# A change to a kernel

A Trainium2 kernel in raw Bass. Each change is traced through the code before it is run; then its result is given, and at the end why.

## The inputs

From the reference program:

~~~python
kernel_name = 'mk_prb_d2_jaxref_r4_2d0a06'
~~~

The reference program's inputs, by name, type and shape:

~~~text
L0_attn_seq_embeddings: float32 [8, 1024, 256]
L0_attn_in_proj_w: float32 [1024, 256]
L0_attn_conv_w: float32 [512, 1, 4]
L0_attn_conv_b: float32 [512]
L0_attn_x_proj_w: float32 [96, 512]
L0_attn_dt_proj_w: float32 [512, 64]
L0_attn_dt_proj_b: float32 [512]
L0_attn_A_log: float32 [512, 16]
L0_attn_D: float32 [512]
L0_attn_out_proj_w: float32 [256, 512]
L0_attn_ffn_w1: float32 [1024, 256]
L0_attn_ffn_b1: float32 [1024]
L0_attn_ffn_w2: float32 [256, 1024]
L0_attn_ffn_b2: float32 [256]
L0_ffn_scores: float32 [1024, 8]
L0_ffn_expert_weights: float32 [1024, 2]
L0_ffn_top_experts: int32 [1024, 2]
L0_ffn_w1: float32 [256, 2048]
L0_ffn_w2: float32 [2048, 256]
L1_attn_qkv_w: float32 [256, 768]
L1_attn_qkv_b: float32 [768]
L1_attn_w1_write: float32 [256, 64]
L1_attn_w2_write: float32 [256, 64]
L1_attn_w1_read: float32 [256, 64]
L1_attn_w2_read: float32 [256, 64]
L1_attn_memv_w: float32 [256, 256]
L1_attn_memv_b: float32 [256]
L1_attn_memg_w: float32 [256, 16]
L1_attn_memg_b: float32 [16]
L1_attn_mem_scale: float32 [16]
L1_attn_out_w: float32 [256, 256]
L1_attn_out_b: float32 [256]
L1_attn_J: float32 [6, 6]
L1_attn_decays: float32 [16]
L1_ffn_W1: float32 [1024, 256]
L1_ffn_b1: float32 [1024]
L1_ffn_W2: float32 [256, 1024]
L1_ffn_b2: float32 [256]
L1_ffn_scale: float32 []
~~~

## The kernel

This version passes the check below. Parts that the changes do not touch are left out, as marked.

~~~python
from contextlib import ExitStack
import concourse.bass as bass
from concourse import mybir
F32 = mybir.dt.float32
F32R = mybir.dt.float32r
BF16 = mybir.dt.bfloat16
ALU = mybir.AluOpType
ACT = mybir.ActivationFunctionType
AX_X = mybir.AxisListType.X
P = 128
B, S, D = 8, 1024, 256
NT = S // P
KD = D // P
HALF = 512
NC = S // HALF
TC = HALF // P
DI, NS, DTR, NCONV = 512, 16, 64, 4
MI = DI // P
FF = 1024
MF = FF // P
ME = 2048 // P
H, DH, NG = 16, 16, 8
VC = 2 * (DH + 1)
VW = 64
SLOTS = 4
NPQ = 21
FCH = 3
FR = 7 * H
EPS = 1e-5
CAP = 30.0
LN_UNITS = [("xt", c, k) for c in range(NC) for k in range(KD)]
WEIGHTS = [("in", KD * 2 * DI), ("xproj", MI * (DTR + 2 * NS)), ("dt", DI), ("oproj", MI * D), ("qk", KD * 2 * D), ("ta", KD * 464), ("tb", KD * 320), ("out", KD * D),
           ("g1", KD * FF), ("g2", MF * D), ("f1", KD * FF), ("f2", MF * D)]
PARAMS = [("convw", MI * NCONV), ("convb", MI), ("dtb", MI), ("alog", MI * NS), ("dskip", MI), ("fb1", MF),
# ... lines 35 to 37 left out
def columns(layout):
    at, out = 0, {}
    for name, n in layout:
        out[name] = (at, at + n)
        at += n
    return out, at
W_AT, W_ALL_COLS = columns(WEIGHTS)
W_COLS = W_AT["f1"][0]
P_AT, P_COLS = columns(PARAMS)
def ring_plan(units):
    plan, owner, count = {}, {}, {"a": 0, "v": 0}
    for n, (name, banks, drainers) in enumerate(units):
        need = {"a": 0, "v": 0}
        for bank in banks:
            for who, k in owner.get(bank, {}).items():
                need[who] = max(need[who], k)
        for who in drainers:
            count[who] += 1
        for bank in banks:
            owner[bank] = {who: count[who] for who in drainers}
        assert name not in plan
        plan[name] = (banks, n + 1, need, dict(owner[banks[0]]))
    return plan
def narrow(names, start=0):
    return [(name, [4 + (start + i) % 4], who) for i, (name, who) in enumerate(names)]
def moe_names():
    out = [(u, "a") for u in LN_UNITS]
    for c in range(NC):
        out += [(("h", c, m), "a") for m in range(ME)]
    return out
def layer0_names():
    out = [(u, "a") for u in LN_UNITS]
    for c in range(NC):
        out += [(("xm", c, m), "a") for m in range(MI)]
        out += [(("res", c, t), "a") for t in range(TC)]
        out += [(("xd", c), "v")]
        out += [(("dl", c, m), "v") for m in range(MI)]
        for n in range(NS):
            out += [(("B", c, n), "a"), (("C", c, n), "v")]
        out += [(("yt", c, m), "a") for m in range(MI)]
        out += [(("m", c, k), "a") for k in range(KD)]
        out += [(("h", c, m), "a") for m in range(MF)]
    return out + [(("mu",), "v"), (("var",), "v")]
def layer1_names():
    out = [(("1",) + u, "a") for u in LN_UNITS]
    for t in range(NT):
        out += [(("pa", t), "av"), (("pb", t), "av")]
    out += [(("lt", c), "a") for c in range(NC)]
    out += [(("jw", c), "a") for c in range(NC)]
    for ch in range(FCH):
        for c in range(NC):
            out += [(("fw", ch, c), "v"), (("fr", ch, c), "v")]
    out += [(("qk", 0, i, c), "av") for i in range(2) for c in range(NC)]
    out += [(("ms",), "v")]
    return out + [(("qk", 1, i, c), "av") for i in range(2) for c in range(NC)]
TILE_ORDER = (0, 7, 1, 6, 2, 5, 3, 4)
LAST_TILE = TILE_ORDER[-1]
# ... lines 95 to 98 left out
    def maxima(i):
        if i < len(sm):
            ev.append(sm[i])
        if 0 < i - ROWS_LAG < len(sm) and (i - ROWS_LAG + 1) % (2 * NT) == 0:
            ev.append(("mt", (i - ROWS_LAG) // (2 * NT)))
# ... lines 104 to 118 left out
def exps_plan():
    plan, at = [], 0
    for u, (_, _, jt) in enumerate(EXPS):
        width = (NT - jt) * P
        if at + width > RING_COLS:
            at = 0
        need = max([n + 1 for n, (a, w, _) in enumerate(plan) if a < at + width and at < a + w], default=0)
        plan.append((at, width, need))
        at += width
    return plan
MAX_LEAD = 24
ROWS_LAG = 2
LO_LAG = 1
PV_LAG = 3
TURN_LAG = 2
EVENTS = attention_events()
EXPS = [e for e in EVENTS if e[0] == "st"]
RING_COLS = 3 * S
EXPS_AT = exps_plan()
LO_POOL = (4, 5, 6, 7)
WIDE = [[4, 5], [6, 7], [0, 1]]
def wide_units():
    who = {"sm": "v", "st": "a", "mt": "av", "ot": "v"}
    units = [e for e in EVENTS if e[0] in who]
    return [(e, WIDE[i % 3], who[e[0]]) for i, e in enumerate(units)]
def tail_names():
    out = [(("zt", k, c), "a") for c in range(NC) for k in range(KD)]
    out += [(("e1", k, c), "v") for k in range(KD) for c in range(NC)]
    out += [(("e2", q), "v") for q in range(MF // 2)]
    for c in range(NC):
        out += [(("g", c, m), "a") for m in range(MF)]
    return out
MOE_PLAN = ring_plan(narrow(moe_names()))
_units = narrow(layer0_names())
_units += narrow(layer1_names(), len(_units))
_units += wide_units()
_units += narrow(tail_names())
ROW_PLAN = ring_plan(_units)
def lo_count(u, who):
    return sum(1 for e in EXPS[:u] if (e[2] in LO_POOL) == (who == "p"))
def build(nc, x_in, w_in, p_in, moe1_in, moe2_in, resid, out):
    ctx = ExitStack()
    with ctx:
        def sb(name, shape, dt=F32, where=ctx):
            return where.enter_context(nc.sbuf_tensor(name, shape, dt))
        def sem(name):
            return ctx.enter_context(nc.semaphore(name))
# ... lines 166 to 174 left out
        pick_r = sb("pick_r", [2 * 2 * NS, 2 * NS], F32R)
        out_bias = sb("out_bias", [P, D])
        ew_sum = sb("ew_sum", [P, NT])
        ln_stats = sb("ln_stats", [P, NT, 6])
        ln_mv = sb("ln_mv", [P, NT, 2])
        ln_std = sb("ln_std", [P, NT])
        ln_rstd = sb("ln_rstd", [P, NT])
        row_stats = sb("row_stats", [P, 4, 6])
        row_mv = sb("row_mv", [P, 2])
        row_q = sb("row_q", [P, 8])
        def weight(name, k=None):
            a, b = W_AT[name]
            v = w_all[:, a:b]
            return v if k is None else v.rearrange("p (k n) -> p k n", k=k)
        def param(name):
            a, b = P_AT[name]
            return p_all[:, a:b]
        ident = param("ident")
# ... lines 193 to 195 left out
        def place(at, *buffers):
            views = []
            for name, shape, *dt in buffers:
                views.append(nc.alloc_sbuf_tensor_at(name, shape, dt[0] if dt else F32, offset=at))
                n = 4
                for extent in shape[1:]:
                    n *= extent
                at += -(-n // 32) * 32
            assert at <= arena_end, (at, arena_end)
            return views + [at]
        w_mlp0, = place(mlp0_at, ("w_mlp0", [P, W_ALL_COLS - W_COLS]))[:-1]
        k_odd, = place(mlp0_at, ("k_odd", [P, SLOTS, S], F32R))[:-1]
        w_up0 = w_mlp0[:, 0:KD * FF].rearrange("p (k n) -> p k n", k=KD)
        w_down0 = w_mlp0[:, KD * FF:].rearrange("p (k n) -> p k n", k=MF)
        moe1, moe2, moe_xn, moe_h, _ = place(
            arena_at, ("moe1", [P, KD, ME * P]), ("moe2", [P, ME, D]), ("moe_xn", [P, NT, D]),
            ("moe_h", [P, 3, HALF]))
        (mix, raw, xm, delta, du, gate, dt_low, bc_parts, b_wide, decay, state, carry, mT, h0, _) = place(
            arena_at, ("mix", [P, NT, D]), ("raw", [P, MI, NCONV - 1 + HALF]), ("xm", [P, MI, HALF]),
            ("delta", [P, MI, HALF]), ("du", [P, MI, HALF]), ("gate", [P, TC, DI]), ("dt_low", [DTR, HALF]),
            ("bc_parts", [4 * NS, HALF], F32R), ("b_wide", [P, 3, HALF]), ("decay", [P, 2, MI, HALF]),
            ("state", [P, 3, MI, HALF]), ("carry", [P, NS, MI]), ("mT", [P, KD, HALF]), ("h0", [P, 3, HALF]))
        yT = xm
        (vals, z, rows, rden, seq, smax, body_at) = place(
            arena_at, ("vals", [P, NT * H * VC + VW], F32R), ("z", [P, NT, D]), ("rows", [P, 2, S], F32R),
            ("rden", [P, NT, 2]), ("seq", [P, NT, 2, DH]), ("smax", [P, NT, H]))
        vals_pad = vals[:, NT * H * VC:]
        vals_by_head = vals[:, 0:NT * H * VC].rearrange("p (t h s d) -> p t h s d", t=NT, h=H, s=2)
# ... lines 224 to 242 left out
        zT, g1, g2, h1, done, _ = place(
            body_at, ("zT", [P, KD, S]), ("g1", [P, KD, FF]), ("g2", [P, MF, D]), ("h1", [P, 3, HALF]),
            ("done", [P, NT // 2, 2, D]))
        ps = ctx.enter_context(nc.psum_tensor("ps", [P, 8, 512], F32))
# ... lines 247 to 249 left out
        def acc_tile(tt):
            return ps[:, tt // 2, (tt % 2) * D:(tt % 2 + 1) * D]
# ... lines 252 to 265 left out
        ring_filled = sem("ring_filled")
        drained_a = sem("drained_a")
        drained_v = sem("drained_v")
# ... lines 269 to 285 left out
        driven = sem("driven")
        scanned = sem("scanned")
        weighed = sem("weighed")
        state_read = sem("state_read")
        y_gated = sem("y_gated")
        h_read = sem("h_read")
        acc_read = sem("acc_read")
        row_sum = sem("row_sum")
        l1_clear = sem("l1_clear")
        rows_in = sem("rows_in")
        outer_done = sem("outer_done")
        lines_read = sem("lines_read")
        lines_sq = sem("lines_sq")
# ... lines 299 to 320 left out
        neg_in = [sem(f"neg_in{g}") for g in range(NG)]
        per_round = [
            x_loaded, mlp0_in, chain_v, chain_a, chain_p, ring_filled, drained_a,
            drained_v, ln_var, ln_sqrt, xn_done, resid_in, pad_zero,
            tap_done, conv_done, silu_done, gate_done, bc_hi, dt_done,
            dl_clamped, dl_log, du_done, skip_done, decay_done, driven,
            scanned, weighed, state_read, y_gated, h_read, acc_read,
            row_sum, l1_clear, rows_in, outer_done, lines_read, lines_sq,
            lines_sqrt, gates_read, lines_done, feat_w_done, feat_r_done, sig_done, k_odd_clear, stacks_clear,
            pt_read, exps_hi_done, exps_lo_v, exps_lo_p, v_summed, vals_hi,
            vals_done, oT_done, seq_done, z_done, out_sum, out_left] + q_in + k_in + neg_in
        def claim(plan, unit):
            banks, _, need, _ = plan[unit]
            if need["a"]:
                nc.tensor.wait_ge(drained_a, need["a"])
            if need["v"]:
                nc.tensor.wait_ge(drained_v, need["v"])
            return ps[:, banks[0]:banks[-1] + 1, :].rearrange("p b n -> p (b n)")
        def full(eng, plan, unit):
            banks, ready, _, _ = plan[unit]
            eng.wait_ge(ring_filled, ready)
            return ps[:, banks[0]:banks[-1] + 1, :].rearrange("p b n -> p (b n)")
        def drained(eng, plan, unit, who):
            eng.wait_ge(drained_a if who == "a" else drained_v, plan[unit][3][who])
        chain = {"v": 0, "a": 0, "p": 0}
        def link(who, ins):
            chain[who] += 1
            signal = {"v": chain_v, "a": chain_a, "p": chain_p}[who]
            ins.then_inc(signal, 1)
            {"v": nc.vector, "a": nc.scalar, "p": nc.gpsimd}[who].wait_ge(signal, chain[who])
        def end_round(eng, n, leader=False):
            chain.update(v=0, a=0, p=0)
            eng.sem_inc(round_done, 1)
            if leader:
                eng.wait_ge(round_done, 5)
                for one in per_round + [round_done]:
                    eng.sem_clear(one)
                eng.sem_inc(round_go, 1)
            else:
                eng.wait_ge(round_go, n)
                eng.sem_inc(round_seen, 1)
        def wide(ap, middle):
            return ap.unsqueeze(1).broadcast_to([ap.shape[0], middle, ap.shape[1]])
        def tokens(t, n=P, shift=1):
            return slice(shift + t * P, shift + t * P + n)
        def products(eng, dst, c6):
            by_q = dst[:, :, :].rearrange("p t (q h) -> p t q h", h=H)
            at = 0
            for p in range(6):
                n = 6 - p
                last = eng.tensor_tensor(by_q[:, :, at:at + n, :],
                                         c6[:, :, :, p].unsqueeze(2).broadcast_to([P, NT, n, H]),
                                         c6[:, :, :, p:6].rearrange("p t h q -> p t q h"), ALU.mult)
                at += n
            return last
# ... lines 376 to 424 left out
                def maxima_rows(g):
                    for who in "av":
                        drained(sp, ROW_PLAN, ("mt", g), who)
                    for row, part in ((48, neg_hi), (49, neg_lo)):
                        sp.dma_start(qs[row:128:64, g % SLOTS, :].bitcast(F32), part.bitcast(F32))\
                          .then_inc(neg_in[g], 16)
# ... lines 431 to 451 left out
        def _(pe):
            mm, tp = nc.tensor.matmul, nc.tensor.transpose
            def normalised_T(plan, prefix, xn, base):
                for unit in LN_UNITS:
                    _, c, k = unit
                    bank = claim(plan, prefix + unit)
                    pe.wait_ge(xn_done, base + TC * (c + 1))
                    for tt in range(TC):
                        last = tp(bank[:, tt * P:(tt + 1) * P], xn[:, TC * c + tt, k * P:(k + 1) * P], ident)
                    last.then_inc(ring_filled, 1)
            def mlp(plan, tag, c, n_hidden, up, src, down, hidden, base, fresh):
                for m in range(n_hidden + 1):
                    if m < n_hidden:
                        bank = claim(plan, (tag, c, m))
                        for k in range(KD):
                            last = mm(bank, up[:, k, m * P:(m + 1) * P], src[k], start=(k == 0), stop=(k == KD - 1))
                        last.then_inc(ring_filled, 1)
                    if m >= 1:
                        j = m - 1
                        drained(pe, plan, (tag, c, j), "a")
                        for tt in range(TC):
                            last = mm(acc_tile(tt), hidden[:, (base + j) % 3, tt * P:(tt + 1) * P], down[:, j, :],
                                      start=(fresh and j == 0 and tt % 2 == 0), stop=(j == n_hidden - 1),
                                      skip_group_check=True)
                        last.then_inc(h_read, 1)
# ... lines 477 to 489 left out
            def layer0(c):
# ... lines 491 to 493 left out
                for m in range(MI):
                    bank = claim(plan, ("xm", c, m))
                    for k in range(KD):
                        last = mm(bank, w[:, k, m * P:(m + 1) * P], xT[:, k, tokens(TC * c, HALF)],
                                  start=(k == 0), stop=(k == KD - 1))
                    last.then_inc(ring_filled, 1)
                for t in range(TC):
                    bank = claim(plan, ("res", c, t))
                    for k in range(KD):
                        last = mm(bank, xT[:, k, tokens(TC * c + t)], w[:, k, DI:2 * DI],
                                  start=(k == 0), stop=(k == KD - 1))
                    last.then_inc(ring_filled, 1)
                w = weight("xproj", MI)
                bank = claim(plan, ("xd", c))
                for m in range(MI):
                    pe.wait_ge(silu_done, MI * c + m + 1)
                    last = mm(bank[0:DTR + 2 * NS, :], w[:, m, :], xm[:, m, :], start=(m == 0), stop=(m == MI - 1))
                last.then_inc(ring_filled, 1)
                w = weight("dt")
                for m in range(MI):
                    bank = claim(plan, ("dl", c, m))
                    pe.wait_ge(dt_done, c + 1)
                    mm(bank, w[0:DTR, m * P:(m + 1) * P], dt_low[:, :], start=True, stop=True)\
                        .then_inc(ring_filled, 1)
                def spread(n):
                    for name, col in (("B", n), ("C", NS + n)):
                        bank = claim(plan, (name, c, n))
                        mm(bank, pick_r[:, col:col + 1].broadcast_to([4 * NS, P]), bc_parts[:, :],
                           start=True, stop=True).then_inc(ring_filled, 1)
                def add_y(u):
                    for d in range(MI):
                        for t in range(TC):
                            last = mm(y_acc[:, t, d * P:(d + 1) * P],
                                      state[:, (c * (NS + 1) + u) % 3, d, t * P:(t + 1) * P], ident,
                                      is_transpose=True, start=(u == 0 and d == 0), stop=(u == NS),
                                      skip_group_check=True)
                    last.then_inc(state_read, 1)
                drained(pe, plan, ("xd", c), "v")
                spread(0)
                spread(1)
                if c:
                    pe.wait_ge(acc_read, 2 * c)
                    pe.wait_ge(y_gated, TC * c)
                pe.wait_ge(skip_done, c + 1)
                add_y(0)
                for n in range(NS):
                    if n + 2 < NS:
                        spread(n + 2)
                    pe.wait_ge(weighed, c * NS + n + 1)
                    add_y(n + 1)
                for d in range(MI):
                    bank = claim(plan, ("yt", c, d))
                    for t in range(TC):
                        if d == 0:
                            pe.wait_ge(y_gated, TC * c + t + 1)
                        last = tp(bank[:, t * P:(t + 1) * P], gate[:, t, d * P:(d + 1) * P], ident)
                    last.then_inc(ring_filled, 1)
                w = weight("oproj", MI)
                drained(pe, plan, ("yt", c, MI - 1), "a")
                for k in range(KD):
                    bank = claim(plan, ("m", c, k))
                    for d in range(MI):
                        last = mm(bank, w[:, d, k * P:(k + 1) * P], yT[:, d, :], start=(d == 0), stop=(d == MI - 1))
                    last.then_inc(ring_filled, 1)
                drained(pe, plan, ("m", c, KD - 1), "a")
                for tt in range(TC):
                    for k in range(KD):
                        mm(acc_tile(tt)[:, k * P:(k + 1) * P], mT[:, k, tt * P:(tt + 1) * P], ident,
                           is_transpose=True, start=(tt % 2 == 0 and k == 0), stop=False, skip_group_check=True)
                mlp(plan, "h", c, MF, w_up0, [mT[:, k, :] for k in range(KD)], w_down0, h0,
                    MF * c, False)
            def attention():
                plan = ROW_PLAN
                u = 0
                for e in EVENTS:
                    kind, h = e[0], e[1]
                    g = h // 2
                    if kind == "sm":
                        it = e[2]
                        both = claim(plan, e)
                        if it == 0 and h % 2 == 0:
                            pe.wait_ge(q_in[g], 96 if g < SLOTS else 128)
                            pe.wait_ge(k_in[g], 96)
                        width = (it + 1) * P
# ... lines 578 to 637 left out
            def layer1():
# ... lines 639 to 681 left out
                def project(g):
                    for i in range(2):
                        for c in range(NC):
                            bank = claim(plan, ("qk", g, i, c))
                            for k in range(KD):
                                last = mm(bank, w[:, k, i * D + g * P:i * D + (g + 1) * P],
                                          xT[:, k, tokens(TC * c, HALF)], start=(k == 0), stop=(k == KD - 1))
                            last.then_inc(ring_filled, 1)
# ... lines 690 to 700 left out
                for c in range(NC):
                    for k in range(KD):
                        bank = claim(plan, ("zt", k, c))
                        pe.wait_ge(z_done, 1)
                        for tt in range(TC):
                            last = tp(bank[:, tt * P:(tt + 1) * P], z[:, TC * c + tt, k * P:(k + 1) * P], ident)
                        last.then_inc(ring_filled, 1)
                pe.wait_ge(rows_in, 160)
                for k in range(KD):
                    for c in range(NC):
                        bank = claim(plan, ("e1", k, c))
                        mm(bank, odd[0:4, k * P:(k + 1) * P], even[0:4, c * HALF:(c + 1) * HALF],
                           start=True, stop=True).then_inc(ring_filled, 1)
                by_c = even[:, :].rearrange("e (r i c) -> e c r i", r=4, c=4)
                for q in range(MF // 2):
                    bank = claim(plan, ("e2", q))
                    for j in range(2):
                        last = mm(bank[:, j * D:(j + 1) * D].rearrange("p (r i) -> p r i", r=4),
                                  odd_hi[:, j * P:(j + 1) * P], by_c[:, q], start=True, stop=True)
                    last.then_inc(ring_filled, 1)
                for c in range(NC):
                    if c:
                        pe.wait_ge(acc_read, 4 + 2 * c)
                    else:
                        drained(pe, plan, ("st", H - 1, LAST_TILE), "a")
                        drained(pe, plan, ("sm", H - 1, LAST_TILE), "v")
                    drained(pe, plan, ("zt", 1, c), "a")
                    for tt in range(TC):
                        for k in range(KD):
                            mm(acc_tile(tt), zT[:, k, (TC * c + tt) * P:(TC * c + tt + 1) * P],
                               weight("out", KD)[:, k, :], start=(tt % 2 == 0 and k == 0), stop=False,
                               skip_group_check=True)
                    drained(pe, plan, ("e2", MF // 2 - 1), "v")
                    mlp(plan, "g", c, MF, g1, [xT[:, k, tokens(TC * c, HALF)] for k in range(KD)], g2, h1,
                        MF * (NC + c), False)
            with pe.Fori(0, B) as b:
                normalised_T(ROW_PLAN, (), mix, 0)
                for c in range(NC):
                    layer0(c)
                bank = claim(ROW_PLAN, ("mu",))
                pe.wait_ge(row_sum, 1)
                mm(bank[:, 0:1], param("mean"), row_mv[:, 0:1], start=True, stop=True).then_inc(ring_filled, 1)
                bank = claim(ROW_PLAN, ("var",))
                pe.wait_ge(row_sum, 2)
                mm(bank[:, 0:1], param("mean"), row_q[:, 1:2], start=True, stop=True).then_inc(ring_filled, 1)
                layer1()
                end_round(pe, b + 2)
        @block.scalar
        def _(act):
            def f(out_, in_, func, **kw):
                return nc.scalar.activation(out_, in_, func, **kw)
            def deviation(n):
                act.wait_ge(ln_var, n)
                f(ln_std[:, :], ln_std[:, :], ACT.Sqrt).then_inc(ln_sqrt, 1)
            def keep_xT(plan, prefix):
                for unit in LN_UNITS:
                    _, c, k = unit
                    bank = full(act, plan, prefix + unit)
                    f(xT[:, k, tokens(TC * c, HALF)], bank, ACT.Copy).then_inc(drained_a, 1)
            def hidden(plan, tag, c, n_hidden, func, bias, dst, base):
                for m in range(n_hidden):
                    bank = full(act, plan, (tag, c, m))
                    if base + m >= 3:
                        act.wait_ge(h_read, base + m - 2)
                    kw = {"bias": bias[:, m:m + 1]} if bias is not None else {}
                    f(dst[:, (base + m) % 3, :], bank, func, **kw).then_inc(drained_a, 1)
# ... lines 767 to 780 left out
            def layer0(c):
# ... lines 782 to 805 left out
                for m in range(MI):
                    f(du[:, m, :], du[:, m, :], ACT.Ln, bias=1.0).then_inc(dl_log, 1)
                def b_wide_copy(n):
                    j = c * NS + n
                    bank = full(act, plan, ("B", c, n))
                    if j >= 3:
                        act.wait_ge(driven, j - 2)
                    f(b_wide[:, j % 3, :], bank, ACT.Copy).then_inc(drained_a, 1)
                b_wide_copy(0)
                drained(act, plan, ("dl", c, MI - 1), "v")
                for n in range(NS):
                    j = c * NS + n
                    if j >= 2:
                        act.wait_ge(scanned, MI * (j - 1))
                    for d in range(MI):
                        f(decay[:, j % 2, d, :], delta[:, d, :], ACT.Exp,
                          scale=neg_a[:, d * NS + n:d * NS + n + 1]).then_inc(decay_done, 1)
                    if n + 1 < NS:
                        b_wide_copy(n + 1)
                for d in range(MI):
                    bank = full(act, plan, ("yt", c, d))
                    f(yT[:, d, :], bank, ACT.Copy).then_inc(drained_a, 1)
                for k in range(KD):
                    bank = full(act, plan, ("m", c, k))
                    f(mT[:, k, :], bank, ACT.Copy).then_inc(drained_a, 1)
                hidden(plan, "h", c, MF, ACT.Gelu, param("fb1"), h0, MF * c)
            def attention():
                plan = ROW_PLAN
                u = 0
                for e in EVENTS:
                    if e[0] == "mt":
                        g = e[1]
                        both = full(act, plan, e)
                        if g:
                            act.wait_ge(neg_in[g - 1], 32)
                        f(neg_hi, both[0:2, :], ACT.Copy, scale=-1.0).then_inc(drained_a, 1)
                    elif e[0] == "st":
                        h, jt = e[1], e[2]
                        both = full(act, plan, e)
                        if u == 0:
                            for slot in range(SLOTS):
                                act.wait_ge(q_in[slot], 96)
                                act.wait_ge(k_in[slot], 96)
                        at, width, used = EXPS_AT[u]
                        if used:
                            act.wait_ge(pt_read, used)
                        f(exps[:, at:at + width], both[:, 0:width], ACT.Exp,
                          scale=float(DH) ** -0.5).then_inc(drained_a, 1)
                        drained(act, plan, e, "a")
                        f(exps_hi[:, at:at + width], exps[:, at:at + width], ACT.Copy)\
                            .then_inc(exps_hi_done, 1)
                        u += 1
            def layer1():
# ... lines 859 to 876 left out
                def keep_hi(g):
                    for i, hi in enumerate((parts[g][0], parts[g][2])):
                        for c in range(NC):
                            bank = full(act, plan, ("qk", g, i, c))
                            f(hi[:, c * HALF:(c + 1) * HALF], bank, ACT.Identity,
                              bias=param("qkb")[:, 2 * i + g:2 * i + g + 1]).then_inc(drained_a, 1)
                keep_hi(0)
                drained(act, plan, ("ms",), "v")
# ... lines 885 to 888 left out
                attention()
                for c in range(NC):
                    for k in range(KD):
                        bank = full(act, plan, ("zt", k, c))
                        f(zT[:, k, c * HALF:(c + 1) * HALF], bank, ACT.Copy).then_inc(drained_a, 1)
                for c in range(NC):
                    hidden(plan, "g", c, MF, ACT.Gelu, param("gb1"), h1, MF * (NC + c))
            with act.Fori(0, B) as b:
                deviation(1)
                keep_xT(ROW_PLAN, ())
                for c in range(NC):
                    layer0(c)
                act.wait_ge(ln_var, 2)
# ... lines 902 to 905 left out
        def _(dve):
            V = nc.vector
# ... lines 908 to 938 left out
            def layer0(c):
# ... lines 940 to 965 left out
                for m in range(MI):
                    drained(dve, plan, ("dl", c, m), "v")
                    V.tensor_tensor(du[:, m, :], delta[:, m, :], xm[:, m, :], ALU.mult).then_inc(du_done, 1)
                for n in range(NS):
                    j = c * NS + n
                    slot = (c * (NS + 1) + n + 1) % 3
                    dve.wait_ge(driven, j + 1)
                    for d in range(MI):
                        dve.wait_ge(decay_done, MI * j + d + 1)
                        V.tensor_tensor_scan(state[:, slot, d, :], decay[:, j % 2, d, :], state[:, slot, d, :],
                                             carry[:, n, d:d + 1] if c else 0.0, ALU.mult, ALU.add)\
                            .then_inc(scanned, 1)
                    dve.wait_ge(scanned, MI * (j + 1))
                    if c == 0:
                        link("v", V.tensor_copy(carry[:, n, :], state[:, slot, :, HALF - 1]))
                    bank = full(dve, plan, ("C", c, n))
                    V.tensor_tensor(state[:, slot, :, :], state[:, slot, :, :], wide(bank, MI), ALU.mult)\
                        .then_inc(weighed, 1)
                    dve.wait_ge(weighed, j + 1)
                    dve.sem_inc(drained_v, 1)
                dve.wait_ge(state_read, (c + 1) * (NS + 1))
                for t in range(TC):
                    V.tensor_tensor(gate[:, t, :], y_acc[:, t, :], gate[:, t, :], ALU.mult).then_inc(y_gated, 1)
                dve.wait_ge(h_read, MF * (c + 1))
                for a in range(2):
                    t = TC * c + 2 * a
                    V.tensor_tensor(mix[:, t:t + 2, :], ps[:, a, :].rearrange("p (t d) -> p t d", t=2),
                                    wide(param("fb2"), 2), ALU.add).then_inc(acc_read, 1)
                    dve.wait_ge(acc_read, 2 * c + a + 1)
                    link("v", V.bn_stats(row_stats[:, 2 * c + a, :], mix[:, t:t + 2, :].rearrange("p t d -> p (t d)")))
            def finish_layer0():
                V.bn_aggr(row_mv[:, :], row_stats[:, :, :].rearrange("p a b -> p (a b)")).then_inc(row_sum, 1)
                bank = full(dve, ROW_PLAN, ("mu",))
                dve.wait_ge(row_sum, 1)
                V.tensor_copy(row_q[:, 0:1], bank[:, 0:1]).then_inc(drained_v, 1)
                drained(dve, ROW_PLAN, ("mu",), "v")
                link("v", V.tensor_tensor(row_q[:, 4:5], row_mv[:, 0:1], row_q[:, 0:1], ALU.subtract))
                V.scalar_tensor_tensor(row_q[:, 1:2], row_q[:, 4:5], row_q[:, 4:5], row_mv[:, 1:2], ALU.mult,
                                       ALU.add).then_inc(row_sum, 1)
                bank = full(dve, ROW_PLAN, ("var",))
                V.tensor_scalar(row_q[:, 2:3], bank[:, 0:1], EPS, None, ALU.add).then_inc(drained_v, 1)
                drained(dve, ROW_PLAN, ("var",), "v")
                dve.sem_inc(ln_var, 1)
                dve.wait_ge(ln_sqrt, 2)
                link("v", V.reciprocal(row_q[:, 3:4], row_q[:, 2:3]))
                for t in range(NT):
                    last = V.tensor_scalar(mix[:, t, :], mix[:, t, :], row_q[:, 0:1], row_q[:, 3:4], ALU.subtract,
                                           ALU.mult)
                link("v", last)
                dve.wait_ge(resid_in, 16)
                link("v", V.tensor_tensor(x_row[:, :, :], x_row[:, :, :], mix[:, :, :], ALU.add))
            def line_coordinates(t):
                dve.wait_ge(outer_done, t + 1)
                o = outer[:, t % 2]
                at = 0
                for i in range(3):
                    last = V.tensor_tensor(lines[:, t, :, at:at + 3 - i], o[:, :, i, i + 1:4], o[:, :, i + 1:4, i],
                                           ALU.subtract)
                    at += 3 - i
                last.then_inc(lines_read, 1)
            def keep_lo(g):
                for i, (hi, lo) in enumerate((parts[g][0:2], parts[g][2:4])):
                    for c in range(NC):
                        bank = full(dve, ROW_PLAN, ("qk", g, i, c))
                        drained(dve, ROW_PLAN, ("qk", g, i, c), "a")
                        half = slice(c * HALF, (c + 1) * HALF)
                        V.scalar_tensor_tensor(lo[:, half], bank, param("qkb")[:, 2 * i + g:2 * i + g + 1],
                                               hi[:, half].bitcast(F32), ALU.add, ALU.subtract)\
                            .then_inc(drained_v, 1)
# ... lines 1035 to 1089 left out
            def attention():
                plan = ROW_PLAN
                u = made = 0
                for e in EVENTS:
                    kind = e[0]
                    if kind == "sm":
                        h, it = e[1], e[2]
                        both = full(dve, plan, e)
                        V.tensor_reduce(smax[:, it, h:h + 1], both[:, 0:(it + 1) * P], AX_X, ALU.max)\
                            .then_inc(drained_v, 1)
                    elif kind == "lo":
                        if e[2] not in LO_POOL:
                            dve.wait_ge(exps_hi_done, made + 1)
                            at, width, _ = EXPS_AT[made]
                            V.tensor_tensor(exps_lo[:, at:at + width], exps[:, at:at + width],
                                            exps_hi[:, at:at + width].bitcast(F32), ALU.subtract)\
                                .then_inc(exps_lo_v, 1)
                        made += 1
                    elif kind == "mt":
                        drained(dve, plan, e, "a")
                        V.scalar_tensor_tensor(neg_lo, full(dve, plan, e)[0:2, :], -1.0,
                                               neg_hi.bitcast(F32), ALU.mult, ALU.subtract)\
                            .then_inc(drained_v, 1)
                    elif kind == "pv":
                        h, jt = e[1], e[2]
                        u += 1
                        if jt in (TC - 1, LAST_TILE):
                            half = slice(0, HALF) if jt < TC else slice(HALF, S)
                            dve.wait_ge(pt_read, u)
                            if h >= 2 and h % 2 == 0 and jt < TC:
                                full(dve, plan, ("ot", h // 2 - 1))
                            V.tensor_copy(oT[VW * (h % 2):VW * (h % 2 + 1), half], pv_acc[:, half])\
                                .then_inc(oT_done, 1)
                    elif kind == "ot":
                        g = e[1]
                        bank = full(dve, plan, e)[:, 0:NT * VC].rearrange("p (t h d) -> p t h d", t=NT, h=2)
                        link("v", V.reciprocal(rden[:, :, :], bank[:, :, :, DH]))
                        V.tensor_tensor(seq[:, :, :, :], bank[:, :, :, 0:DH],
                                        rden[:, :, :].unsqueeze(3).broadcast_to([P, NT, 2, DH]), ALU.mult)\
                            .then_inc(drained_v, 1)
                        drained(dve, plan, e, "v")
                        part = z[:, :, g * 2 * DH:(g + 1) * 2 * DH]
                        last = V.tensor_tensor(part, part, seq[:, :, :, :].rearrange("p t h d -> p t (h d)"), ALU.add)
                last.then_inc(z_done, 1)
            def layer1():
# ... lines 1135 to 1141 left out
                for k in range(KD):
                    for c in range(NC):
                        bank = full(dve, plan, ("e1", k, c))
                        half = slice(c * HALF, (c + 1) * HALF)
                        V.scalar_tensor_tensor(g1[:, k, half], bank, scale, w1[:, k, half], ALU.mult, ALU.add)\
                            .then_inc(drained_v, 1)
                for q in range(MF // 2):
                    bank = full(dve, plan, ("e2", q))
                    V.scalar_tensor_tensor(g2[:, 2 * q:2 * q + 2, :], bank.rearrange("p (k n) -> p k n", k=2), scale,
                                           w2[:, 2 * q:2 * q + 2, :], ALU.mult, ALU.add).then_inc(drained_v, 1)
                link("v", V.tensor_tensor(x_row[:, :, :], x_row[:, :, :], wide(out_bias[:, :], NT), ALU.add))
                for c in range(NC):
                    dve.wait_ge(h_read, MF * (NC + c + 1))
                    for a in range(2):
                        i = 2 * c + a
                        V.tensor_tensor(done[:, i, :, :], ps[:, a, :].rearrange("p (t d) -> p t d", t=2),
                                        x_row[:, 2 * i:2 * i + 2, :], ALU.add).then_inc(out_sum, 1)
                        dve.wait_ge(out_sum, i + 1)
                        dve.sem_inc(acc_read, 1)
# ... lines 1161 to 1170 left out
        def _(pool):
            G = nc.gpsimd
# ... lines 1173 to 1239 left out
def _slices(w):
    k = w.shape[0] // P
    return w.reshape(k, P, -1).transpose(1, 0, 2).reshape(P, -1)
def _cols(v):
    return v.reshape(-1, P).T
def kernel(**inputs):
# ... lines 1246 to 1250 left out
    def everywhere(v):
        return np.broadcast_to(v.reshape(1, -1), (P, v.size))
    def padded(m):
        out = np.zeros((P, m.shape[1]), f32)
        out[:m.shape[0]] = m
        return out
# ... lines 1257 to 1308 left out
    args = [nc.dram_tensor(k, v.shape, mybir.dt.from_np(v.dtype), kind="ExternalInput").ap()
            for k, v in arrays.items()]
    resid = nc.dram_tensor("resid", (B, S, D), F32, kind="Internal").ap()
    out = nc.dram_tensor("out", (B, S, D), F32, kind="ExternalOutput").ap()
# ... lines 1313 to 1315 left out
~~~

## The check

Each version is built for the chip and then run in the instruction-level simulator with its race detector on. The run must end, and the outputs must be finite and agree with the reference within bounds. A version can fail by a data race, a semaphore race, a deadlock, NaN or inf, wrong values, a read of memory that it has not written, or a refusal by the build. The simulator fills memory that was never written with NaN and refuses most reads of bytes that still belong to an earlier tile.

## Change 1, to the kernel above

~~~diff
--- before.py
+++ after.py
@@ -65,19 +65,43 @@
     for c in range(NC):
         out += [(("h", c, m), "a") for m in range(ME)]
     return out
-def layer0_names():
-    out = [(u, "a") for u in LN_UNITS]
+def fill(c, n):
+    if c == 0:
+        return None
+    if n < MF:
+        return ("h", c - 1, n)
+    if OUT_FROM <= n < OUT_FROM + TC:
+        return ("o", c - 1, n - OUT_FROM)
+    return None
+OUT_FROM = MF + 2
+def layer0_units():
+    out = narrow([(u, "a") for u in LN_UNITS])
+    def b_unit(c, n):
+        return (("B", c, n), [4], "a")
+    def c_unit(c, n):
+        return (("C", c, n), [5 + n % 2], "v")
     for c in range(NC):
-        out += [(("xm", c, m), "a") for m in range(MI)]
-        out += [(("res", c, t), "a") for t in range(TC)]
-        out += [(("xd", c), "v")]
-        out += [(("dl", c, m), "v") for m in range(MI)]
+        names = [(("xm", c, m), "a") for m in range(MI)]
+        names += [(("res", c, t), "a") for t in range(TC)]
+        names += [(("xd", c), "v")]
+        names += [(("dl", c, m), "v") for m in range(MI)]
+        out += narrow(names)
+        out += [b_unit(c, 0), c_unit(c, 0), b_unit(c, 1), c_unit(c, 1)]
         for n in range(NS):
-            out += [(("B", c, n), "a"), (("C", c, n), "v")]
-        out += [(("yt", c, m), "a") for m in range(MI)]
-        out += [(("m", c, k), "a") for k in range(KD)]
-        out += [(("h", c, m), "a") for m in range(MF)]
-    return out + [(("mu",), "v"), (("var",), "v")]
+            if n + 2 < NS:
+                out += [b_unit(c, n + 2)]
+            if fill(c, n):
+                out += [(fill(c, n), [7], "a" if n < MF else "v")]
+            if n + 2 < NS:
+                out += [c_unit(c, n + 2)]
+        names = [(("yt", c, m), "a") for m in range(MI)]
+        names += [(("m", c, k), "a") for k in range(KD)]
+        if c == NC - 1:
+            names += [(("h", c, m), "a") for m in range(MF)]
+            names += [(("o", c, t), "v") for t in range(TC)]
+            names += [(("mu",), "v"), (("var",), "v")]
+        out += narrow(names)
+    return out
 def layer1_names():
     out = [(("1",) + u, "a") for u in LN_UNITS]
     for t in range(NT):
@@ -149,7 +173,7 @@
         out += [(("g", c, m), "a") for m in range(MF)]
     return out
 MOE_PLAN = ring_plan(narrow(moe_names()))
-_units = narrow(layer0_names())
+_units = layer0_units()
 _units += narrow(layer1_names(), len(_units))
 _units += wide_units()
 _units += narrow(tail_names())
@@ -179,7 +203,7 @@
         ln_mv = sb("ln_mv", [P, NT, 2])
         ln_std = sb("ln_std", [P, NT])
         ln_rstd = sb("ln_rstd", [P, NT])
-        row_stats = sb("row_stats", [P, 4, 6])
+        row_stats = sb("row_stats", [P, NT, 6])
         row_mv = sb("row_mv", [P, 2])
         row_q = sb("row_q", [P, 8])
         def weight(name, k=None):
@@ -214,7 +238,7 @@
             arena_at, ("mix", [P, NT, D]), ("raw", [P, MI, NCONV - 1 + HALF]), ("xm", [P, MI, HALF]),
             ("delta", [P, MI, HALF]), ("du", [P, MI, HALF]), ("gate", [P, TC, DI]), ("dt_low", [DTR, HALF]),
             ("bc_parts", [4 * NS, HALF], F32R), ("b_wide", [P, 3, HALF]), ("decay", [P, 2, MI, HALF]),
-            ("state", [P, 3, MI, HALF]), ("carry", [P, NS, MI]), ("mT", [P, KD, HALF]), ("h0", [P, 3, HALF]))
+            ("state", [P, 3, MI, HALF]), ("carry", [P, NS, MI]), ("mT", [P, KD, HALF]), ("h0", [P, MF, HALF]))
         yT = xm
         (vals, z, rows, rden, seq, smax, body_at) = place(
             arena_at, ("vals", [P, NT * H * VC + VW], F32R), ("z", [P, NT, D]), ("rows", [P, 2, S], F32R),
@@ -289,6 +313,8 @@
         state_read = sem("state_read")
         y_gated = sem("y_gated")
         h_read = sem("h_read")
+        gelu_done = sem("gelu_done")
+        tile_mixed = sem("tile_mixed")
         acc_read = sem("acc_read")
         row_sum = sem("row_sum")
         l1_clear = sem("l1_clear")
@@ -324,7 +350,7 @@
             drained_v, ln_var, ln_sqrt, xn_done, resid_in, pad_zero,
             tap_done, conv_done, silu_done, gate_done, bc_hi, dt_done,
             dl_clamped, dl_log, du_done, skip_done, decay_done, driven,
-            scanned, weighed, state_read, y_gated, h_read, acc_read,
+            scanned, weighed, state_read, y_gated, gelu_done, tile_mixed, h_read, acc_read,
             row_sum, l1_clear, rows_in, outer_done, lines_read, lines_sq,
             lines_sqrt, gates_read, lines_done, feat_w_done, feat_r_done, sig_done, k_odd_clear, stacks_clear,
             pt_read, exps_hi_done, exps_lo_v, exps_lo_p, v_summed, vals_hi,
@@ -515,11 +541,11 @@
                     pe.wait_ge(dt_done, c + 1)
                     mm(bank, w[0:DTR, m * P:(m + 1) * P], dt_low[:, :], start=True, stop=True)\
                         .then_inc(ring_filled, 1)
-                def spread(n):
-                    for name, col in (("B", n), ("C", NS + n)):
-                        bank = claim(plan, (name, c, n))
-                        mm(bank, pick_r[:, col:col + 1].broadcast_to([4 * NS, P]), bc_parts[:, :],
-                           start=True, stop=True).then_inc(ring_filled, 1)
+                def spread(name, n):
+                    bank = claim(plan, (name, c, n))
+                    col = n if name == "B" else NS + n
+                    mm(bank, pick_r[:, col:col + 1].broadcast_to([4 * NS, P]), bc_parts[:, :],
+                       start=True, stop=True).then_inc(ring_filled, 1)
                 def add_y(u):
                     for d in range(MI):
                         for t in range(TC):
@@ -529,17 +555,24 @@
                                       skip_group_check=True)
                     last.then_inc(state_read, 1)
                 drained(pe, plan, ("xd", c), "v")
-                spread(0)
-                spread(1)
+                for n in range(2):
+                    spread("B", n)
+                    spread("C", n)
                 if c:
-                    pe.wait_ge(acc_read, 2 * c)
                     pe.wait_ge(y_gated, TC * c)
                 pe.wait_ge(skip_done, c + 1)
                 add_y(0)
                 for n in range(NS):
                     if n + 2 < NS:
-                        spread(n + 2)
+                        spread("B", n + 2)
+                    step = fill(c, n)
+                    if step and step[0] == "h":
+                        mlp0_up(*step[1:])
+                    elif step:
+                        mlp0_down(*step[1:])
                     pe.wait_ge(weighed, c * NS + n + 1)
+                    if n + 2 < NS:
+                        spread("C", n + 2)
                     add_y(n + 1)
                 for d in range(MI):
                     bank = claim(plan, ("yt", c, d))
@@ -556,12 +589,26 @@
                         last = mm(bank, w[:, d, k * P:(k + 1) * P], yT[:, d, :], start=(d == 0), stop=(d == MI - 1))
                     last.then_inc(ring_filled, 1)
                 drained(pe, plan, ("m", c, KD - 1), "a")
-                for tt in range(TC):
-                    for k in range(KD):
-                        mm(acc_tile(tt)[:, k * P:(k + 1) * P], mT[:, k, tt * P:(tt + 1) * P], ident,
-                           is_transpose=True, start=(tt % 2 == 0 and k == 0), stop=False, skip_group_check=True)
-                mlp(plan, "h", c, MF, w_up0, [mT[:, k, :] for k in range(KD)], w_down0, h0,
-                    MF * c, False)
+                if c == NC - 1:
+                    for m in range(MF):
+                        mlp0_up(c, m)
+                    for t in range(TC):
+                        mlp0_down(c, t)
+            def mlp0_up(c, m):
+                bank = claim(ROW_PLAN, ("h", c, m))
+                for k in range(KD):
+                    last = mm(bank, w_up0[:, k, m * P:(m + 1) * P], mT[:, k, :], start=(k == 0), stop=(k == KD - 1))
+                last.then_inc(ring_filled, 1)
+            def mlp0_down(c, t):
+                bank = claim(ROW_PLAN, ("o", c, t))
+                for k in range(KD):
+                    mm(bank[:, k * P:(k + 1) * P], mT[:, k, t * P:(t + 1) * P], ident, is_transpose=True,
+                       start=(k == 0), stop=False, skip_group_check=True)
+                pe.wait_ge(gelu_done, c + 1)
+                for m in range(MF):
+                    last = mm(bank[:, 0:D], h0[:, m, t * P:(t + 1) * P], w_down0[:, m, :], start=False,
+                              stop=(m == MF - 1), skip_group_check=True)
+                last.then_inc(ring_filled, 1)
             def attention():
                 plan = ROW_PLAN
                 u = 0
@@ -720,7 +767,7 @@
                     last.then_inc(ring_filled, 1)
                 for c in range(NC):
                     if c:
-                        pe.wait_ge(acc_read, 4 + 2 * c)
+                        pe.wait_ge(acc_read, 2 * c)
                     else:
                         drained(pe, plan, ("st", H - 1, LAST_TILE), "a")
                         drained(pe, plan, ("sm", H - 1, LAST_TILE), "v")
@@ -732,7 +779,7 @@
                                skip_group_check=True)
                     drained(pe, plan, ("e2", MF // 2 - 1), "v")
                     mlp(plan, "g", c, MF, g1, [xT[:, k, tokens(TC * c, HALF)] for k in range(KD)], g2, h1,
-                        MF * (NC + c), False)
+                        MF * c, False)
             with pe.Fori(0, B) as b:
                 normalised_T(ROW_PLAN, (), mix, 0)
                 for c in range(NC):
@@ -822,13 +869,26 @@
                           scale=neg_a[:, d * NS + n:d * NS + n + 1]).then_inc(decay_done, 1)
                     if n + 1 < NS:
                         b_wide_copy(n + 1)
+                    step = fill(c, n - 1) if n else None
+                    if step and step[0] == "h":
+                        m = step[2]
+                        f(h0[:, m, :], full(act, plan, step), ACT.Identity, bias=param("fb1")[:, m:m + 1])\
+                            .then_inc(drained_a, 1)
+                    if c and n == MF:
+                        drained(act, plan, ("h", c - 1, MF - 1), "a")
+                        f(h0[:, :, :], h0[:, :, :], ACT.Gelu).then_inc(gelu_done, 1)
                 for d in range(MI):
                     bank = full(act, plan, ("yt", c, d))
                     f(yT[:, d, :], bank, ACT.Copy).then_inc(drained_a, 1)
                 for k in range(KD):
                     bank = full(act, plan, ("m", c, k))
                     f(mT[:, k, :], bank, ACT.Copy).then_inc(drained_a, 1)
-                hidden(plan, "h", c, MF, ACT.Gelu, param("fb1"), h0, MF * c)
+                if c == NC - 1:
+                    for m in range(MF):
+                        ins = f(h0[:, m, :], full(act, plan, ("h", c, m)), ACT.Gelu, bias=param("fb1")[:, m:m + 1])
+                        ins.then_inc(drained_a, 1)
+                    drained(act, plan, ("h", c, MF - 1), "a")
+                    act.sem_inc(gelu_done, 1)
             def attention():
                 plan = ROW_PLAN
                 u = 0
@@ -892,7 +952,7 @@
                         bank = full(act, plan, ("zt", k, c))
                         f(zT[:, k, c * HALF:(c + 1) * HALF], bank, ACT.Copy).then_inc(drained_a, 1)
                 for c in range(NC):
-                    hidden(plan, "g", c, MF, ACT.Gelu, param("gb1"), h1, MF * (NC + c))
+                    hidden(plan, "g", c, MF, ACT.Gelu, param("gb1"), h1, MF * c)
             with act.Fori(0, B) as b:
                 deviation(1)
                 keep_xT(ROW_PLAN, ())
@@ -983,17 +1043,23 @@
                         .then_inc(weighed, 1)
                     dve.wait_ge(weighed, j + 1)
                     dve.sem_inc(drained_v, 1)
+                    step = fill(c, n - 1) if n else None
+                    if step and step[0] == "o":
+                        mixed(*step[1:])
                 dve.wait_ge(state_read, (c + 1) * (NS + 1))
                 for t in range(TC):
                     V.tensor_tensor(gate[:, t, :], y_acc[:, t, :], gate[:, t, :], ALU.mult).then_inc(y_gated, 1)
-                dve.wait_ge(h_read, MF * (c + 1))
-                for a in range(2):
-                    t = TC * c + 2 * a
-                    V.tensor_tensor(mix[:, t:t + 2, :], ps[:, a, :].rearrange("p (t d) -> p t d", t=2),
-                                    wide(param("fb2"), 2), ALU.add).then_inc(acc_read, 1)
-                    dve.wait_ge(acc_read, 2 * c + a + 1)
-                    link("v", V.bn_stats(row_stats[:, 2 * c + a, :], mix[:, t:t + 2, :].rearrange("p t d -> p (t d)")))
+                if c == NC - 1:
+                    for t in range(TC):
+                        mixed(c, t)
+            def mixed(c, tt):
+                t = TC * c + tt
+                bank = full(dve, ROW_PLAN, ("o", c, tt))
+                V.tensor_tensor(mix[:, t, :], bank[:, 0:D], param("fb2"), ALU.add).then_inc(drained_v, 1)
+                drained(dve, ROW_PLAN, ("o", c, tt), "v")
+                V.bn_stats(row_stats[:, t, :], mix[:, t, :]).then_inc(tile_mixed, 1)
             def finish_layer0():
+                dve.wait_ge(tile_mixed, NT)
                 V.bn_aggr(row_mv[:, :], row_stats[:, :, :].rearrange("p a b -> p (a b)")).then_inc(row_sum, 1)
                 bank = full(dve, ROW_PLAN, ("mu",))
                 dve.wait_ge(row_sum, 1)
@@ -1151,7 +1217,7 @@
                                            w2[:, 2 * q:2 * q + 2, :], ALU.mult, ALU.add).then_inc(drained_v, 1)
                 link("v", V.tensor_tensor(x_row[:, :, :], x_row[:, :, :], wide(out_bias[:, :], NT), ALU.add))
                 for c in range(NC):
-                    dve.wait_ge(h_read, MF * (NC + c + 1))
+                    dve.wait_ge(h_read, MF * (c + 1))
                     for a in range(2):
                         i = 2 * c + a
                         V.tensor_tensor(done[:, i, :, :], ps[:, a, :].rearrange("p (t d) -> p t d", t=2),
~~~

### Trace

1. The hunks in order.
   - Plan: `layer0_names` becomes `layer0_units`. `fill(c, n)` puts chunk c-1's MLP inside chunk c's scan. B uses bank 4, C uses banks 5 and 6, and fills use bank 7.
   - `row_stats` goes from 4 to NT rows, and `h0` from 3 to MF slots.
   - `gelu_done` and `tile_mixed` are new and are added to `per_round`.
   - PE: `spread` is split by name, C moves after the `weighed` wait, and the wait on `acc_read` is dropped. `mlp0_up` and `mlp0_down` replace the transposes and `mlp`, and the tail bases lose their layer-0 part.
   - ACT: Identity fills, then one Gelu in place. The last chunk is done directly.
   - DVE: `mixed` replaces the two-bank read, and `finish_layer0` waits for `tile_mixed`.

2. Does PE issue in plan order? The plan gives B0 C0 B1 C1, then for each n B(n+2), fill, C(n+2). PE runs `spread("B", n + 2)`, the fill, the `weighed` wait and `spread("C", n + 2)`. At c=1, n=0 that is B2, h0, C2. At n=10 it is B12, o0, C12. At n=13 it is B15, o3, C15, and n=14 and 15 add none. The `ring_filled` numbers match.

3. Is the ACT drain order equal to the plan's? The plan has B0 B1 B2 h0 B3 h1 ... B9 h7 B10. ACT copies B0, then B1 at n=0, B2 and h0 at n=1, B3 and h1 at n=2, and B9 and h7 at n=8. Then `if c and n == MF` waits for h7 and runs Gelu. The counts agree.

4. DVE order: the plan has C10, C11, o0, C12, o1, C13, o2, C14, o3, C15. DVE iteration 11 drains C11 and then `mixed` for `fill(c, 10)` = o0. Iterations 12, 13 and 14 give C12 o1, C13 o2 and C14 o3. Each `drained_v` increment is followed by a wait or comes after the wait on `weighed`, so no increment overtakes another.

5. Can the single bank 4 or bank 7 lock up? At n=11 PE claims B13, which needs B12 drained. ACT does that in its iteration 11 once `driven` reaches the B copy's j-2 and `scanned` covers iteration 9. Neither depends on PE's present step. Then o1 needs o0 drained by DVE iteration 11, which needs C11 and B11, both issued at PE n=9. The state slot for n=11 last held u=9, read by `add_y(9)` at PE n=8. At n=13, o3 needs o2, drained in DVE iteration 13 with C13 issued at n=11. No cycle appears.

6. Start of a chunk: 13 narrow units put dl on banks 5, 6, 7, 4. B0 needs dl3 drained by DVE. ACT issues its Ln work before `b_wide_copy(0)`, so the printed order lets that drain come first. B1 needs only B0's copy, which precedes ACT's wait on dl.

7. C banks: C(n+2) shares 5+n%2 with C(n), whose `drained_v` follows `weighed`, just waited on by PE. The DVE then increments without further needs. This closes.

8. Does the rotation of layer 1 shift? The old count was 4+2*59+2 = 124. The new one is 4+51+77 = 132. Both are 0 modulo 4, so layer 1 keeps its banks.

9. Is `y_acc` still protected after `acc_read` goes? The layer-0 MLP output no longer uses banks 0 and 1. What remains is the gate read, covered by `pe.wait_ge(y_gated, TC * c)`. In layer 1, bank pair [0, 1] comes after PE waited for `y_gated` in the yt loop.

10. mT and h0 lifetimes. mT of chunk 0 is read until o3 at c=1, n=13. ACT overwrites it only after ("m", 1, k) is filled, a later matmul on PE. The Trainium skill's TensorE page says matmuls complete in program order. h0 of chunk 1 is written after ("h", 1, m) is filled, also behind o3. The in-place Gelu waits for all eight Identity writes, and PE waits for `gelu_done` ≥ 1.

11. Could `act.sem_inc(gelu_done, 1)` race with the Gelu increment? PE waited for value 1 before filling o(0,0), and ACT later waits on `ring_filled` beyond that unit. The two increments are ordered, and chunk 1 waits for 2.

12. PSUM accumulation in `mlp0_down`: the k=0 transpose has start, k=1 writes columns 128 to 255 without it, then eight matmuls add. The Trainium skill's PSUM page says start clears the whole bank's bits and an fp32 transpose sets them, so k=1 overwrites and the matmuls accumulate. The claim keeps any other group out of the bank.

13. DVE used to wait for `h_read` at the end of each chunk. What did this cover? yT = xm is read by the "m" matmuls. Chunk 1's raw data comes from ACT drains of ("xm", 1, m), behind ACT's mT copies, which waited for the "m" fills. Anything consuming that raw data comes after the reads. `mix` rows were read by the opening transposes, whose xT drains came long before.

14. Statistics: eight `bn_stats` of 256 elements replace four of 512, with equal weights in `bn_aggr` over 48 columns. `tile_mixed` reaches 8 = NT. The add precedes each stats read through `drained`. `fb2` is 256 wide, matching `bank[:, 0:D]`.

15. Tail: `h_read` now starts at 0. ACT uses base 0 then 8, PE the same, DVE waits for 8 and 16. `acc_read` reaches 2 before chunk 1's accumulators. All are consistent.

16. Hidden users: k_odd shares bytes with `w_mlp0`, and its clear is in pool lines left out. A hidden wait on `h_read` or old `acc_read` totals would hang, or leave the clear unordered. None is visible, and the place of the `mlp0_in` wait is left out too.

17. Space: h0 grows by 10,240 B. The layer-0 arena sums to 8192+8256+4*8192+2*2048+6144+16384+24576+256+4096+16384 = 121,152 B, against 110,912 before. The attention layout shares this arena: 35,648 B before `body_at`, and then 12,288 B rings, if hi and lo match `exps`, plus query and key stacks. It may well be the larger, but `arena_end` and those lines are left out, so the total cannot be formed.

18. Weighing: every printed plan, wait and lifetime closes. The riskiest new access is h0 and mT held across chunk 1's scan. It is closed by the `full` waits on ("m", 1, k) and ("h", 1, m), which follow o3 in PE order. What remains is the unseen space limit and unseen waits on changed counters, so the forecast is a pass.

Verdict before the run: it passes the check (chance of passing: 77 in 100).

### Result

The version passed the check.

## Why change 1 passed

A near version failed with a data race:

~~~text
RaceCondition: Single-core race (core 0)
READ(b_wide_63) without proper synchronization with prior op WRITE(b_wide_63) which is Activation instruction #197, but this READ is only synchronized with Activation instructions through #192.
Prior Instruction I-4451 : ACT Activation wait:S[driven]>=16 out=[dt.float32@b_wide_63_set:[[1536, 128], [1, 512]]] in=[dt.float32@ps_set+2048:[[4096, 128], [1, 512]], 0, 1, 0] func=ActivationFunctionType.Copy  update:S[drained_a]++1
[cut]
~~~

From that version to this one:

~~~diff
--- before.py
+++ after.py
@@ -870,8 +870,9 @@
                     if n + 1 < NS:
                         b_wide_copy(n + 1)
-                    step = fill(c, n)
+                    step = fill(c, n - 1) if n else None
                     if step and step[0] == "h":
-                        bank = full(act, plan, step)
-                        f(h0[:, n, :], bank, ACT.Identity, bias=param("fb1")[:, n:n + 1]).then_inc(drained_a, 1)
+                        m = step[2]
+                        f(h0[:, m, :], full(act, plan, step), ACT.Identity, bias=param("fb1")[:, m:m + 1])\
+                            .then_inc(drained_a, 1)
                     if c and n == MF:
                         drained(act, plan, ("h", c - 1, MF - 1), "a")
~~~

The plan numbers each ACT drain by its place in the order. In `layer0_units`, chunk 1 reads `b_unit(c, n + 2)` and then `fill(c, n)`, so B2 comes before h0. Every `drained(..., "a")` waits for a bare count, so ACT must drain in exactly that order. In iteration n, ACT first runs `b_wide_copy(n + 1)`. With `step = fill(c, n - 1) if n else None`, iteration 1 copies B2 and then drains h0, as planned.

The near version used `step = fill(c, n)`. Iteration 0 of chunk 1 then drained h0 straight after B1, and B2 came one iteration later. The h0 drain delivered the count that the plan gives to B2, so a reader of `b_wide` could start before B2's copy had been written.

The message fits. Its write waits for `driven` >= 16, and `j - 2` = 16 gives j = 18, which is c = 1, n = 2: the copy of B2. The message does not print the reader. It is likely the multiply that raises `driven`, whose lines are left out.

The deciding rule comes from the code: `ring_plan` fixes one drain count per unit for each engine that drains it, and a semaphore count does not tell which unit raised it. The message shows the result of breaking it.

On a chip. No chip run of this version is shown, and a pass in the simulator leaves that open.

The trace in hindsight. The forecast was right. Step 3 decided it: it lists ACT's drains as B2 h0, B3 h1, up to B9 h7, the same as the plan, and this is where the near version broke.

Recounted: 132 units in layer 0, 121,152 B and 35,648 B in the two layouts, and `tile_mixed` reaching 8.

Step 6 (how DVE drains dl after the Ln work), step 13 (users of `raw`), step 16 (hidden waits, the place of the `k_odd` clear) and step 17 (`arena_end`) rested on left-out lines. The pass settles the space limit and the absence of a hang or a reported race there for the checker. Step 3 did not follow the count through to the reader of `b_wide`.

To carry over. When units of different kinds share one drain counter whose values come from a planned order, list each draining engine's order over the first trips and compare it with the plan. A swap of two neighbouring drains lets a reader pass on the wrong unit's count.
